# Causal-mask seeding of the score banks split into 64×64 TensorE tiles, with a re-laid mask constant

A Trainium2 kernel in raw Bass, reviewed for correctness before it was run.

## The reference

~~~python
import numpy as np
import jax
import jax.numpy as jnp
def _softmax(x, axis=-1):
    return jax.nn.softmax(x, axis=axis)
def _gelu(x):
    return jax.nn.gelu(x, approximate=True)
def _silu(x):
    return jax.nn.silu(x)
def _sigmoid(x):
    return jax.nn.sigmoid(x)
def _layernorm(x, axis=-1, eps=1e-05):
    m = jnp.mean(x, axis=axis, keepdims=True)
    v = jnp.var(x, axis=axis, keepdims=True)
    return (x - m) / jnp.sqrt(v + eps)
def _scatter_add(tgt, idx, src, axis=0):
    return tgt.at[idx].add(src)
def _segment_sum(src, seg, n):
    return jax.ops.segment_sum(src, seg, n)
kernel_name = 'mk_prb_d1_jaxref_r8_0a79ff'
def setup_inputs(seed: int=0):
    np.random.seed(seed)
    _w = jnp.asarray
    def _L0_attn_setup():
        import jax, jax.numpy as jnp
        import numpy as np
        D_MODEL = 128
        N_HEADS = 16
        D_HEAD = 64
        LAMBDA_INIT = 0.8
        key = jax.random.key(seed)
        ks = jax.random.split(key, 6)
        B, S = (2, 256)
        std = 0.02
        x = jax.random.normal(ks[0], (B, S, D_MODEL), dtype=jnp.float32)
        Wq = jax.random.normal(ks[1], (D_MODEL, 2 * N_HEADS * D_HEAD), dtype=jnp.float32) * std
        Wk = jax.random.normal(ks[2], (D_MODEL, 2 * N_HEADS * D_HEAD), dtype=jnp.float32) * std
        Wv = jax.random.normal(ks[3], (D_MODEL, 2 * N_HEADS * D_HEAD), dtype=jnp.float32) * std
        Wo = jax.random.normal(ks[4], (N_HEADS * D_HEAD, D_MODEL), dtype=jnp.float32) * std
        lq1 = jnp.zeros((D_HEAD,), dtype=jnp.float32)
        lk1 = jnp.zeros((D_HEAD,), dtype=jnp.float32)
        lq2 = jnp.zeros((D_HEAD,), dtype=jnp.float32)
        lk2 = jnp.zeros((D_HEAD,), dtype=jnp.float32)
        return {'x': x, 'Wq': Wq, 'Wk': Wk, 'Wv': Wv, 'Wo': Wo, 'lq1': lq1, 'lk1': lk1, 'lq2': lq2, 'lk2': lk2}
    _L0_attn_in = _L0_attn_setup()
    def _L0_ffn_setup():
        import jax, jax.numpy as jnp
        import numpy as np
        T, Z, D_DIM = (8, 256, 128)
        N_EXP, P_SLOT, H = (64, 32, 128)
        LN_EPS = 1e-05
        key = jax.random.key(seed)
        k = jax.random.split(key, 5)
        s = 0.02
        return {'x': jax.random.normal(k[0], (T, Z, D_DIM), dtype=jnp.float32), 'phi_w': jax.random.normal(k[1], (N_EXP * P_SLOT, D_DIM), dtype=jnp.float32) * s, 'phi_b': jax.random.normal(k[2], (N_EXP * P_SLOT,), dtype=jnp.float32) * s, 'expert_w': jax.random.normal(k[3], (N_EXP, D_DIM, H), dtype=jnp.float32) * s, 'expert_b': jax.random.normal(k[4], (N_EXP, H), dtype=jnp.float32) * s}
    _L0_ffn_in = _L0_ffn_setup()
    _d = {'L0_attn_x': _L0_attn_in['x'], 'L0_attn_Wq': _L0_attn_in['Wq'], 'L0_attn_Wk': _L0_attn_in['Wk'], 'L0_attn_Wv': _L0_attn_in['Wv'], 'L0_attn_Wo': _L0_attn_in['Wo'], 'L0_attn_lq1': _L0_attn_in['lq1'], 'L0_attn_lk1': _L0_attn_in['lk1'], 'L0_attn_lq2': _L0_attn_in['lq2'], 'L0_attn_lk2': _L0_attn_in['lk2'], 'L0_ffn_phi_w': _L0_ffn_in['phi_w'], 'L0_ffn_phi_b': _L0_ffn_in['phi_b'], 'L0_ffn_expert_w': _L0_ffn_in['expert_w'], 'L0_ffn_expert_b': _L0_ffn_in['expert_b']}
    _x0 = _d['L0_attn_x']
    _d['L0_attn_x'] = jax.random.normal(jax.random.fold_in(jax.random.key(seed), 1), (16, 256, 128), dtype=_x0.dtype)
    del _x0
    return _d
def reference(L0_attn_x, L0_attn_Wq, L0_attn_Wk, L0_attn_Wv, L0_attn_Wo, L0_attn_lq1, L0_attn_lk1, L0_attn_lq2, L0_attn_lk2, L0_ffn_phi_w, L0_ffn_phi_b, L0_ffn_expert_w, L0_ffn_expert_b):
    def _L0_attn_ref(x, Wq, Wk, Wv, Wo, lq1, lk1, lq2, lk2):
        import jax, jax.numpy as jnp
        import numpy as np
        D_MODEL = 128
        N_HEADS = 16
        D_HEAD = 64
        LAMBDA_INIT = 0.8
        B, S, D = x.shape
        h, dh = (N_HEADS, D_HEAD)
        q = (x @ Wq).reshape(B, S, 2, h, dh)
        k = (x @ Wk).reshape(B, S, 2, h, dh)
        v = (x @ Wv).reshape(B, S, 2, h, dh)
        q1, q2 = (q[:, :, 0], q[:, :, 1])
        k1, k2 = (k[:, :, 0], k[:, :, 1])
        v1, v2 = (v[:, :, 0], v[:, :, 1])
        scale = 1.0 / jnp.sqrt(jnp.asarray(dh, dtype=x.dtype))
        lam = jnp.exp(jnp.dot(lq1, lk1)) - jnp.exp(jnp.dot(lq2, lk2)) + LAMBDA_INIT
        causal = jnp.tril(jnp.ones((S, S), dtype=bool))
        neg_inf = jnp.asarray(-1e+30, dtype=x.dtype)
        s1 = jnp.einsum('bshd,bthd->bhst', q1, k1) * scale
        s2 = jnp.einsum('bshd,bthd->bhst', q2, k2) * scale
        s1 = jnp.where(causal, s1, neg_inf)
        s2 = jnp.where(causal, s2, neg_inf)
        a1 = jax.nn.softmax(s1, axis=-1)
        a2 = jax.nn.softmax(s2, axis=-1)
        o = jnp.einsum('bhst,bthd->bshd', a1, v1) - lam * jnp.einsum('bhst,bthd->bshd', a2, v2)
        o = o.reshape(B, S, h * dh) * (1.0 - LAMBDA_INIT)
        return o @ Wo
    def _L0_ffn_ref(x, phi_w, phi_b, expert_w, expert_b):
        import jax, jax.numpy as jnp
        import numpy as np
        T, Z, D_DIM = (8, 256, 128)
        N_EXP, P_SLOT, H = (64, 32, 128)
        LN_EPS = 1e-05
        t, z, d = x.shape
        n = expert_w.shape[0]
        p = phi_w.shape[0] // n
        logits = (jnp.einsum('tzd,ed->tze', x, phi_w) + phi_b).reshape(t, z, n, p)
        D = jax.nn.softmax(logits, axis=3)
        C = jax.nn.softmax(logits, axis=2)
        X_tilde = jnp.einsum('tznp,tzd->npd', D, x)
        X_tilde = jnp.clip(X_tilde, -33000.0, 65000.0)
        mu = jnp.mean(X_tilde, axis=-1, keepdims=True)
        var = jnp.mean(jnp.square(X_tilde - mu), axis=-1, keepdims=True)
        X_tilde = (X_tilde - mu) * jax.lax.rsqrt(var + LN_EPS)
        X_tilde = jnp.tanh(X_tilde)
        Y_tilde = jnp.einsum('npd,ndH->npH', X_tilde, expert_w) + expert_b[:, None, :]
        Y = jnp.einsum('tznp,npH->tzH', C, Y_tilde)
        return Y
    x = L0_attn_x
    xn = _layernorm(x, axis=-1)
    x = x + _L0_attn_ref(xn, L0_attn_Wq, L0_attn_Wk, L0_attn_Wv, L0_attn_Wo, L0_attn_lq1, L0_attn_lk1, L0_attn_lq2, L0_attn_lk2) + _L0_ffn_ref(xn, L0_ffn_phi_w, L0_ffn_phi_b, L0_ffn_expert_w, L0_ffn_expert_b)
    return x
_drawn_inputs = setup_inputs
def setup_inputs(seed=0):
    import zlib
    import numpy as np
    out = dict(_drawn_inputs(seed))
    spreads = {'L0_attn_lq1': (0.0, 2.0),
     'L0_attn_lk1': (0.0, 2.0),
     'L0_attn_lq2': (0.0, 0.8),
     'L0_attn_lk2': (0.0, 0.8)}
    factors = {'L0_attn_Wq': 8.0,
     'L0_attn_Wk': 8.0,
     'L0_attn_Wv': 8.0,
     'L0_attn_Wo': 8.0,
     'L0_ffn_phi_b': 64.0,
     'L0_ffn_phi_w': 8.0,
     'L0_ffn_expert_w': 8.0,
     'L0_ffn_expert_b': 55.394}
    for name, (base, spread) in spreads.items():
        noise = np.random.default_rng([zlib.crc32(name.encode()), seed]).standard_normal(out[name].shape)
        drawn = base * np.exp(spread * noise) if base else spread * noise
        out[name] = jnp.asarray(drawn.astype(out[name].dtype))
    for name, factor in factors.items():
        out[name] = (out[name] * factor).astype(out[name].dtype)
    return out
~~~

## The kernel before

This version passed the check below.

Parts that the change does not touch are left out, as marked.

~~~python
from contextlib import ExitStack
import numpy as np
import concourse.bass as bass
from concourse import mybir
from concourse.alu_op_type import AluOpType as ALU
F32 = mybir.dt.float32
F32R = mybir.dt.float32r
BF16 = mybir.dt.bfloat16
ACT = mybir.ActivationFunctionType
AX = mybir.AxisListType
P = 128
NB, S, D = 16, 256, 128
NT = NB * S
NTT = NT // P
DH = 64
NH = 16
NHH = 2 * NH
G = 4
NG = NHH // G
GV = G * DH
NPAIR = NB // 2
PT = 2 * S
NU = NG * NPAIR
NV = 2 * NU
NE, NP_, NS_ = 64, 32, 2048
NST = NS_ // P
BK = 512
EB = BK // NP_
LAMBDA_INIT = 0.8
OUT_SCALE = 1.0 - LAMBDA_INIT
SCORE_SCALE = DH ** -0.5
EPS = 1e-5
MASKED = -1e30
ITER = NTT
# ... lines 35 to 39 left out
def f32(ap):
    return ap.bitcast(F32)
def product3(pe, out, w_hi, w_lo, m_hi, m_lo, start=True, stop=True):
    pe.matmul(out, w_hi, m_hi, start=start, stop=False, skip_group_check=True)
    pe.matmul(out, w_hi, m_lo, start=False, stop=False, skip_group_check=True)
    return pe.matmul(out, w_lo, m_hi, start=False, stop=stop, skip_group_check=True)
def group_view(w, g):
    return w.rearrange("p (s k r e d) -> k e p s r d", s=2, r=2, e=2, d=DH)[g // 2, g % 2]
def load_projections(eng, env, g):
    raw = env["a_raw"][:].rearrange("p (n s r d) -> p n s r d", n=2, s=2, r=2)
    for n, name in enumerate(("wq", "wk")):
        eng.dma_start(raw[:, n], group_view(env[name], g)).then_inc(env["a_raw_in"], 16)
def load_values(eng, env, g):
    eng.dma_start(env["v_raw"][:].rearrange("p (s r d) -> p s r d", s=2, r=2),
                  group_view(env["wv"], g)).then_inc(env["v_raw_in"], 16)
def load_output(eng, env, g):
    rows = env["wo"].rearrange("(k h r d) m -> k r h d m", h=2, r=2, d=DH)[g // 2, g % 2]
    for h in range(2):
        eng.dma_start(env["wo_raw"][h * DH:(h + 1) * DH, :], rows[h]).then_inc(env["wo_raw_in"], 16)
def value_halves(env):
    for n, scale in enumerate((OUT_SCALE, env["neg_lam"][:])):
        cols = slice(n * P, (n + 1) * P)
        yield scale, env["v_raw"][:, cols], [w[:, cols] for w in env["v_w"]]
def projections_high(nc, act, env, g):
# ... lines 64 to 73 left out
def values_low(nc, dve, env, g):
    for n, (scale, src, dst) in enumerate(value_halves(env)):
        dve.wait_ge(env["v_hi"], 2 * g + n + 1)
        nc.vector.scalar_tensor_tensor(out=dst[1], in0=src, scalar=scale, in1=f32(dst[0]), op0=ALU.mult,
# ... lines 78 to 85 left out
def setup_phase(nc, env):
    NBANK = 6
    with ExitStack() as ctx:
        def sb(name, shape, dt=F32):
            return ctx.enter_context(nc.sbuf_tensor(name, shape, dt))
        def sem(name):
            return ctx.enter_context(nc.semaphore(name))
        phi_w = sb("phi_w", [P, NST, D])
        lqk = sb("lqk", [P, 4, DH])
        lprod = sb("lprod", [P, 2, DH])
        ldot = sb("ldot", [P, 2])
        lexp = sb("lexp", [P, 2])
# ... lines 98 to 105 left out
        ps = ctx.enter_context(nc.psum_tensor("ps_setup", [P, NBANK, BK], F32))
        x_loaded = [sem(f"x_loaded{c}") for c in range(4)]
        loaded = {n: sem("loaded_" + n) for n in ("phi", "l")}
        s_const = sem("s_const")
        job_done = sem("job_done")
        hi_out = sem("hi_out")
# ... lines 112 to 116 left out
        lam_exp = sem("lam_exp")
        ident, identb, mask = env["ident"], env["identb"], env["mask"]
        xT, phiT, x_sb, neg_lam = env["xT"], env["phiT"], env["xn"], env["neg_lam"]
        x_tiles = env["x"].rearrange("(t p) d -> p t d", p=P)
        QT = NTT // 4
        N_DVE = 5
        jobs = [("phi", i) for i in range(4)] + [("x", i) for i in range(8)]
        def parts(kind, i):
            return [t[:, i * BK:(i + 1) * BK] for t in (phiT if kind == "phi" else xT)]
        block = ctx.enter_context(nc.Block())
        @block.sync
        def _(sp):
            for c in (0, 2):
                sp.dma_start(x_sb[:, c * QT:(c + 1) * QT, :], x_tiles[:, c * QT:(c + 1) * QT, :]
                             ).then_inc(x_loaded[c], 16)
            for i, v in enumerate(("lq1", "lk1", "lq2", "lk2")):
                sp.dma_start(lqk[:, i, :], env[v].partition_broadcast(P)).then_inc(loaded["l"], 16)
            sp.dma_start(phi_w[:], env["phi_w"].rearrange("(t p) d -> p t d", p=P)).then_inc(loaded["phi"], 16)
            load_output(sp, env, 0)
            sp.dma_start(env["bias"][:], env["phi_b"].partition_broadcast(P)).then_inc(env["bias_in"], 16)
            for q in range(2):
                sp.wait_ge(hi_out, 4 + q + 1)
                sp.wait_ge(lo_out, 4 + q + 1)
                for h in range(2):
                    sp.dma_start(f32(env["xs"][q][h][:]), f32(xT[h][:, q * PT:(q + 1) * PT])
                                 ).then_inc(env["xs_in"][q], 16)
                if q == 0:
                    for h in range(2):
                        sp.dma_start(f32(env["fx"][h][:]), f32(xT[h][:, 0:P])).then_inc(env["fx_in"], 16)
        @block.gpsimd
        def _(pool):
            for t in (ident, identb):
                nc.gpsimd.memset(t[:], 0.0).then_inc(s_const, 1)
            nc.gpsimd.memset(mask[:], 0.0).then_inc(s_const, 1)
            pool.wait_ge(s_const, 3)
            for t in (ident, identb):
                nc.gpsimd.affine_select(out=t[:], in_=t[:], compare_op=ALU.not_equal, fill=1.0, base=0,
                                        pattern=[[-1, P]], channel_multiplier=1).then_inc(s_const, 1)
            nc.gpsimd.affine_select(out=mask[:], in_=mask[:], compare_op=ALU.is_ge, fill=MASKED, base=0,
                                    pattern=[[0, G], [-1, P]], channel_multiplier=1).then_inc(s_const, 1)
            nc.gpsimd.memset(env["o_acc"][:], 0.0)
            nc.gpsimd.memset(env["xt_acc"][:], 0.0)
        @block.scalar
        def _(act):
            for c in (1, 3):
                act.dma_start(x_sb[:, c * QT:(c + 1) * QT, :], x_tiles[:, c * QT:(c + 1) * QT, :]
                              ).then_inc(x_loaded[c], 16)
            load_projections(act, env, 0)
            load_values(act, env, 0)
            def take_hi(n):
                act.wait_ge(job_done, n + 1)
                nc.scalar.activation(parts(*jobs[n])[0], ps[:, n % NBANK, :], ACT.Copy).then_inc(hi_out, 1)
            act.wait_ge(ln_step, 1)
            nc.scalar.activation(root[:], var[:], ACT.Sqrt).then_inc(var_root, 1)
            act.wait_ge(lam_step, 2)
            nc.scalar.activation(lexp[:], ldot[:], ACT.Exp).then_inc(lam_exp, 1)
            for n in range(4):
                take_hi(n)
            projections_high(nc, act, env, 0)
            act.wait_ge(ln_step, 7)
            for t in range(4 * N_DVE, NTT):
                ins = nc.scalar.activation(x_sb[:, t, :], x_sb[:, t, :], ACT.Identity, bias=shift[:, t:t + 1],
                                           scale=rstd[:, t:t + 1])
                if t % 4 == 3:
                    ins.then_inc(xn_act, 1)
            for n in range(4, len(jobs)):
                take_hi(n)
            act.wait_ge(lam_step, 4)
            values_high(nc, act, env, 0)
            output_high(nc, act, env, 0)
        @block.vector
        def _(dve):
            for half in range(2):
                tiles = range(half * NTT // 2, (half + 1) * NTT // 2)
                for t in tiles:
                    if t % QT == 0:
# ... lines 193 to 202 left out
            nc.vector.tensor_reduce(ldot[:], lprod[:], AX.X, ALU.add).then_inc(lam_step, 1)
            dve.wait_ge(var_root, 1)
            nc.vector.reciprocal(quot[:], root[:]).then_inc(ln_step, 1)
            dve.wait_ge(ln_step, 2)
            nc.vector.tensor_tensor(quot[:], quot[:], var[:], ALU.mult).then_inc(ln_step, 1)
            dve.wait_ge(ln_step, 3)
            nc.vector.tensor_tensor(quot[:], quot[:], root[:], ALU.add).then_inc(ln_step, 1)
            dve.wait_ge(ln_step, 4)
            nc.vector.tensor_scalar(quot[:], quot[:], 0.5, None, ALU.mult).then_inc(ln_step, 1)
            dve.wait_ge(ln_step, 5)
            nc.vector.reciprocal(rstd[:], quot[:]).then_inc(ln_step, 1)
            dve.wait_ge(ln_step, 6)
            nc.vector.scalar_tensor_tensor(out=shift[:], in0=mv[:, :, 0], scalar=-1.0, in1=rstd[:], op0=ALU.mult,
                                           op1=ALU.mult).then_inc(ln_step, 1)
            for t in range(4 * N_DVE):
                ins = nc.vector.tensor_scalar(x_sb[:, t, :], x_sb[:, t, :], mv[:, t, 0:1], rstd[:, t:t + 1],
                                              ALU.subtract, ALU.mult)
                if t % 4 == 3:
                    ins.then_inc(xn_dve, 1)
            def take_lo(n):
                hi, lo = parts(*jobs[n])
                dve.wait_ge(hi_out, n + 1)
                nc.vector.tensor_tensor(lo, ps[:, n % NBANK, :], f32(hi), ALU.subtract).then_inc(lo_out, 1)
            for n in range(4):
                take_lo(n)
            projections_low(nc, dve, env, 0)
            dve.wait_ge(lam_exp, 1)
            nc.vector.tensor_tensor(lam[:], lexp[:, 0:1], lexp[:, 1:2], ALU.subtract).then_inc(lam_step, 1)
            dve.wait_ge(lam_step, 3)
            nc.vector.tensor_scalar(neg_lam[:], lam[:], LAMBDA_INIT, -OUT_SCALE, ALU.add, ALU.mult).then_inc(lam_step, 1)
            for n in range(4, len(jobs)):
                take_lo(n)
            values_low(nc, dve, env, 0)
            output_low(nc, dve, env, 0)
        @block.tensor
        def _(pe):
            pe.wait_ge(s_const, 6)
            for n, (kind, i) in enumerate(jobs):
                if n >= NBANK:
                    pe.wait_ge(hi_out, n - NBANK + 1)
                    pe.wait_ge(lo_out, n - NBANK + 1)
                if kind == "phi" and i == 0:
                    pe.wait_ge(loaded["phi"], 16)
                if kind == "x":
                    if i < N_DVE:
                        pe.wait_ge(xn_dve, i + 1)
                    else:
                        pe.wait_ge(xn_act, i - N_DVE + 1)
                for j in range(4):
                    src = phi_w if kind == "phi" else x_sb
                    mm = pe.transpose(ps[:, n % NBANK, j * P:(j + 1) * P], src[:, 4 * i + j, :], ident[:])
                mm.then_inc(job_done, 1)
def main_phase(nc, env):
    with ExitStack() as ctx:
        def sb(name, shape, dt=F32):
            return ctx.enter_context(nc.sbuf_tensor(name, shape, dt))
        def psum(name, banks):
            return ctx.enter_context(nc.psum_tensor(name, [P, banks, BK], F32))
        def sem(name):
            return ctx.enter_context(nc.semaphore(name))
        o_t = [sb(f"o_t{h}", [P, PT], F32R) for h in range(2)]
        qk = [sb(f"qk{q}", [P, 4, PT]) for q in range(2)]
        v_sb = [sb(f"v_sb{q}", [P, 4, GV]) for q in range(2)]
        e0 = [sb(f"e0{q}", [P, G, P]) for q in range(2)]
        e1 = [sb(f"e1{q}", [P, G, S]) for q in range(2)]
        pT = sb("pT", [P, 3, BK])
        neg_max = sb("neg_max", [P, 2, 2 * G])
        total = sb("total", [P, 2, 2 * G])
        inv = sb("inv", [P, 2, 2 * G])
        fxn = sb("fxn", [P, D])
        logit = sb("logit", [P, 2 * NS_])
        disp = sb("disp", [P, 2 * NS_])
        gmax = sb("gmax", [P, 4, EB])
# ... lines 276 to 278 left out
        c_run = sb("c_run", [P, BK])
        ps_tu, ps_s, ps_t, ps_o = psum("ps_tu", 2), psum("ps_s", 3), psum("ps_t", 2), psum("ps_o", 1)
        xs_in, fx_in, bias_in = env["xs_in"], env["fx_in"], env["bias_in"]
        fxn_in = sem("fxn_in")
# ... lines 283 to 286 left out
        qk_dve, qk_act, v_out, lg_out, xt_out, t_out, o_hi, o_lo, wo_out = (
            sem(n) for n in ("qk_dve", "qk_act", "v_out", "lg_out", "xt_out", "t_out", "o_hi", "o_lo", "wo_out"))
        max_done, exp_done, inv_done, norm_done = (sem(n) for n in ("max_done", "exp_done", "inv_done", "norm_done"))
        g_done, d_sub, d_exp, d_sum, d_inv, d_norm = (
            sem(n) for n in ("g_done", "d_sub", "d_exp", "d_sum", "d_inv", "d_norm"))
        m_bank, m_done, c_sub, c_exp, c_bank, c_sum = (
            sem(n) for n in ("m_bank", "m_done", "c_sub", "c_exp", "c_bank", "c_sum"))
        BANKS = (dict(v0=0, v1=1, wo=0, lg=1, xt=0),
# ... lines 295 to 298 left out
        SB = (1, 2, 0)
# ... lines 300 to 305 left out
        def back(it, j, n):
            return it + (j - n) // 4, (j - n) % 4
        ident, identb, mask = env["ident"], env["identb"], env["mask"]
        xT, phiT, o_acc, xt_acc = env["xT"], env["phiT"], env["o_acc"], env["xt_acc"]
        m_all, c_all = env["m_all"], env["c_all"]
        x_sb, xs, a_w, v_w, wo_w = env["xn"], env["xs"], env["a_w"], env["v_w"], env["wo_w"]
        fx, bias, c_dram = env["fx"], env["bias"], env["c_dram"]
        PER = NPAIR // 2
# ... lines 314 to 356 left out
                load_tile(it)
            for it in range(ITER):
                iteration(it, it % PER, it // PER)
            for n in range(4 * NTT - 6, 4 * NTT):
                store_weights(n // 4, n % 4)
            for r in range(2):
                for j in range(4):
                    sp.wait_ge(c_stored[r][j], 16 * (NTT // 2))
        @block.tensor
        def _(pe):
            last_use = {}
            def take_bank(b, by, count):
                if b in last_use:
                    wait(pe, *last_use[b])
                last_use[b] = (by, count)
                return ps_tu[:, b, :]
            def transposes(v, q, k):
                if k == 0:
                    pe.wait_ge(norm_done, v + 1)
                n = 3 * v + k
                bank = ps_t[:, (q + k) % 2, :]
                wait(pe, t_out, n - 1)
                for i in range(4):
                    if k == 2:
                        src = e1[q][:, slot_of(i), P:S]
                    elif i % 2 == 0:
                        src = e0[q][:, 2 * k + i // 2, :]
                    else:
                        src = e1[q][:, slot_of(2 * k + i // 2), 0:P]
                    mm = pe.transpose(bank[:, i * P:(i + 1) * P], src, ident[:])
                mm.then_inc(t_mm, 1)
            def scores(v, j, unit):
                b, q = j % 2, (j // 2) % 2
                if b == 0:
                    pe.wait_ge(qk_dve, 2 * (unit + 1))
                    pe.wait_ge(qk_act, 2 * (unit + 1))
                for n, k in enumerate(SB):
                    wait(pe, exp_done, 3 * (v - 1) + n + 1)
                    heads = G if k == 0 else 2
                    masked = ps_s[:, k, :].rearrange("p (h t) -> p h t", h=heads)
                    if k > 0:
                        masked = masked[:, :, P:S]
                    pe.matmul(masked, identb[:], mask[:, 0:heads, :], start=True, stop=False, skip_group_check=True)
                def head(i, tile):
                    rows, c0 = slice((i % 2) * DH, (i % 2 + 1) * DH), b * S
                    queries = qk[q][rows, i // 2, c0 + tile * P:c0 + (tile + 1) * P]
                    keys = qk[q][rows, 2 + i // 2, c0:c0 + (tile + 1) * P]
                    if tile == 0:
                        out = ps_s[:, 0, i * P:(i + 1) * P]
                    else:
                        out = ps_s[:, 1 + i % 2, (i // 2) * S:(i // 2 + 1) * S]
                    return pe.matmul(out, queries, keys, start=False, stop=True, skip_group_check=True)
                head(0, 1)
                head(1, 0)
                head(3, 0).then_inc(odd_half, 1)
                head(2, 1).then_inc(s_mm[1], 1)
                head(1, 1)
                head(3, 1).then_inc(s_mm[2], 1)
                pe.wait_ge(odd_half, v + 1)
                head(0, 0)
                head(2, 0).then_inc(s_mm[0], 1)
            def logits(t, j):
                pe.wait_ge(fx_in, 32 * (t + 1))
                out = take_bank(BANKS[j]["lg"], lg_out, 4 * t + j + 1)
                product3(pe, out, fx[0][:], fx[1][:], phiT[0][:, j * BK:(j + 1) * BK],
                         phiT[1][:, j * BK:(j + 1) * BK]).then_inc(lg_mm, 1)
            def dispatch(t, j):
                if j == 0:
                    pe.wait_ge(fxn_in, 16 * (t + 1))
                pe.wait_ge(d_norm, 4 * t + j + 1)
                out = take_bank(BANKS[j]["xt"], xt_out, 4 * t + j + 1)
                pe.matmul(out, fxn[:], bank_of(disp, t, j), start=True, stop=True).then_inc(xt_mm, 1)
            def output(v, j, unit):
                b, q = j % 2, (j // 2) % 2
                if b == 0:
                    pe.wait_ge(v_out, 2 * (unit + 1))
                    wait(pe, o_lo, unit)
                pe.wait_ge(t_out, 3 * (v + 1))
                for part in range(3):
                    for i in range(G) if part == 2 else (2 * part, 2 * part + 1):
                        rows, cols = slice((i % 2) * DH, (i % 2 + 1) * DH), slice(i * DH, (i + 1) * DH)
                        if part < 2:
                            mm = pe.matmul(ps_o[rows, 0, b * S:(b + 1) * S], v_sb[q][:, 2 * b, cols],
                                           pT[:, part, (i % 2) * S:(i % 2 + 1) * S],
                                           start=(b == 0 and part == 0), stop=False, skip_group_check=True)
                        else:
                            mm = pe.matmul(ps_o[rows, 0, b * S + P:(b + 1) * S], v_sb[q][:, 2 * b + 1, cols],
                                           pT[:, 2, i * P:(i + 1) * P], start=False, stop=(i >= G - 2),
                                           skip_group_check=True)
                mm.then_inc(av_mm, 1)
            def project(unit, q, g, i, b):
                if i == 0:
                    pe.wait_ge(env["a_hi"], g + 1)
                    pe.wait_ge(env["a_lo"], g + 1)
                    pe.wait_ge(xs_in[q], 32 * (unit // 2 + 1))
                out = take_bank(b, qk_dve if i < 2 else qk_act, 2 * unit + i % 2 + 1)
                product3(pe, out, a_w[0][:, i * P:(i + 1) * P], a_w[1][:, i * P:(i + 1) * P],
                         xs[q][0][:], xs[q][1][:]).then_inc(qk_mm, 1)
            def make_v(unit, q, g, half, b):
                if half == 0:
                    pe.wait_ge(env["v_hi"], 2 * (g + 1))
                    pe.wait_ge(env["v_lo"], 2 * (g + 1))
                out = take_bank(b, v_out, 2 * unit + half + 1)
                for i in range(2):
                    w = slice((2 * half + i) * P, (2 * half + i + 1) * P)
                    mm = product3(pe, out[:, i * GV:(i + 1) * GV], xs[q][0][:, w], xs[q][1][:, w], v_w[0][:], v_w[1][:])
                mm.then_inc(v_mm, 1)
# ... lines 464 to 470 left out
            def step(it, j, g, kk):
# ... lines 472 to 477 left out
                if j % 2 == 1:
                    def qk_part(i):
                        if live(unit + 1, NU):
                            project(unit + 1, (j // 2 + 1) % 2, g + 1 if (kk, j) == (PER - 1, 3) else g, i, use[f"p{i}"])
                    turn(0)
                    qk_part(0)
# ... lines 484 to 487 left out
                    qk_part(3)
                else:
                    turn(0)
                    if live(unit, NU):
# ... lines 492 to 496 left out
                    if live(unit - 2, NU):
                        times_wo(unit - 2, g - 1 if kk == 0 else g, use["wo"])
                if live(v, NV):
                    scores(v, j, unit)
# ... lines 501 to 510 left out
        def _(act):
# ... lines 512 to 516 left out
            def softmax_exp(v, j):
                q = j % 2
                wait(act, t_mm, 3 * (v - 1))
                wait(act, inv_done, v - 1)
                for n, k in enumerate(SB):
                    act.wait_ge(max_done, 3 * v + n + 1)
                    heads, width = (G, P) if k == 0 else (2, S)
                    for i in range(heads):
                        h = i if k == 0 else 2 * (k - 1) + i
                        c = h if k == 0 else G + h
                        dst = e0[q][:, h, :] if k == 0 else e1[q][:, h, :]
                        ins = nc.scalar.activation(dst, ps_s[:, k, i * width:(i + 1) * width], ACT.Exp,
                                                   bias=neg_max[:, q, c:c + 1], accum_out=total[:, q, c:c + 1])
                    ins.then_inc(exp_done, 1)
            def take_v(unit, j, half):
                if live(unit, NU):
                    act.wait_ge(v_mm, 2 * unit + half + 1)
                    wait(act, av_mm, 2 * (unit - 1))
                    nc.scalar.activation(v_sb[(j // 2) % 2][:, 2 * half:2 * half + 2, :],
                                         ps_tu[:, BANKS[j][f"v{half}"], :].rearrange("p (t n) -> p t n", t=2),
                                         ACT.Copy).then_inc(v_out, 1)
            def take_keys(unit, q, i, b):
                act.wait_ge(qk_mm, G * unit + i + 1)
                nc.scalar.activation(qk[q][:, i, :], ps_tu[:, b, :], ACT.Copy).then_inc(qk_act, 1)
            def step(it, j, g, kk):
                v = 4 * it + j
                unit = 2 * it + j // 2
                if j % 2 == 0:
# ... lines 545 to 552 left out
                    transposed_out(v - 2, j % 2, 2)
                else:
                    for k in range(3):
                        transposed_out(v - 2, j % 2, k)
# ... lines 557 to 584 left out
        def _(dve):
            def bank_max(v, j):
                q = j % 2
                for n, k in enumerate(SB):
                    dve.wait_ge(s_mm[k], v + 1)
                    if n == 0:
                        wait(dve, exp_done, 3 * (v - 1))
                    heads = G if k == 0 else 2
                    c = 0 if k == 0 else G + 2 * (k - 1)
                    nc.vector.tensor_reduce(neg_max[:, q, c:c + heads],
                                            ps_s[:, k, :].rearrange("p (h t) -> p h t", h=heads),
                                            AX.X, ALU.max, negate=True).then_inc(max_done, 1)
            def take_queries(unit, q, i, b):
                dve.wait_ge(qk_mm, G * unit + i + 1)
# ... lines 599 to 610 left out
            def inverse(v, q):
                if live(v, NV):
                    dve.wait_ge(exp_done, 3 * v + 3)
                    wait(dve, norm_done, v - 1)
                    nc.vector.reciprocal(inv[:, q, :], total[:, q, :]).then_inc(inv_done, 1)
# ... lines 616 to 630 left out
            def slot_max(t, j):
                if live(t, NTT) and j > 0:
                    wait(dve, m_bank, 3 * t + j - 1)
                    wait(dve, m_done, t)
                    before = bank_of(logit, t, 0) if j == 1 else m_run[:]
                    nc.vector.tensor_tensor(m_run[:], before, bank_of(logit, t, j), ALU.max).then_inc(m_bank, 1)
            def slot_max_end(t):
# ... lines 638 to 661 left out
            def step(it, j, g, kk):
# ... lines 663 to 665 left out
                if j % 2 == 1:
# ... lines 667 to 673 left out
                    if live(g, NG) and (kk, j) == (0, 3) and g > 0:
                        output_low(nc, dve, env, g)
                else:
                    if live(unit - 2, NU):
                        dve.wait_ge(o_hi, unit - 1)
# ... lines 679 to 703 left out
            run(step)
        @block.gpsimd
        def _(pool):
            def step(it, j, g, kk):
                v = 4 * it + j
                t, jj = back(it, j, 1)
                if live(t, NTT):
                    pool.wait_ge(g_done, 4 * t + jj + 1)
                    wait(pool, xt_mm, 4 * (t - 2) + jj + 1)
                    nc.gpsimd.tensor_tensor(by_expert(bank_of(disp, t, jj)), by_expert(bank_of(logit, t, jj)),
                                            gmax[:, jj, :].unsqueeze(2).to_broadcast([P, EB, NP_]),
                                            ALU.subtract).then_inc(d_sub, 1)
# ... lines 716 to 723 left out
                if live(t, NTT) and jj > 0:
# ... lines 725 to 727 left out
                    so_far = bank_of(logit, t, 0) if jj == 1 else c_run[:]
                    nc.gpsimd.tensor_tensor(c_run[:], so_far, bank_of(logit, t, jj), ALU.add).then_inc(c_bank, 1)
                t, jj = back(it, j, 2)
                if live(t, NTT):
# ... lines 732 to 736 left out
                if live(t, NTT):
                    pool.wait_ge(m_done, t + 1)
                    bank = by_expert(bank_of(logit, t, jj))
                    nc.gpsimd.tensor_tensor(bank, bank, m_all[:, t % 2 * NP_:(t % 2 + 1) * NP_].unsqueeze(1)
                                            .to_broadcast([P, EB, NP_]), ALU.subtract).then_inc(c_sub, 1)
            run(step)
def experts_phase(nc, env):
    with ExitStack() as ctx:
        def sb(name, shape, dt=F32):
            return ctx.enter_context(nc.sbuf_tensor(name, shape, dt))
        def sem(name):
            return ctx.enter_context(nc.semaphore(name))
# ... lines 749 to 756 left out
        ps = ctx.enter_context(nc.psum_tensor("ps_e", [P, 8, BK], F32))
# ... lines 758 to 764 left out
        NQ = NST // 4
        NL = NTT // 4
        NDVE = NST // 2
# ... lines 768 to 779 left out
        def _(act):
# ... lines 781 to 789 left out
            for c in range(NQ):
                part = xslot[:, 4 * c:4 * c + 4, :]
                if 4 * c < NDVE:
                    act.wait_ge(xhat, c + 1)
                    nc.scalar.activation(part, part, ACT.Tanh).then_inc(th, 1)
                else:
                    for t in range(4 * c, 4 * c + 4):
                        ins = nc.scalar.activation(xslot[:, t, :], xslot[:, t, :], ACT.Tanh, bias=shift[:, t:t + 1],
# ... lines 798 to 802 left out
            for c in range(NQ):
                act.wait_ge(y_out, c + 1)
                part = slice(4 * c, 4 * c + 4)
                nc.scalar.activation(y_t[0][:, part, :], eb[:, part, :], ACT.Copy).then_inc(y_hi, 1)
        @block.gpsimd
        def _(pool):
            pool.wait_ge(inv_done, 1)
            nc.gpsimd.tensor_copy(c_inv[:, :, 1, :], c_inv[:, :, 0, :]).then_inc(inv_copies, 1)
        @block.vector
        def _(dve):
# ... lines 813 to 845 left out
            for c in range(NQ + 1):
                if c < NQ:
                    dve.wait_ge(y_mm, c + 1)
                    part = slice(4 * c, 4 * c + 4)
                    nc.vector.tensor_tensor(eb[:, part, :], ps[:, 4 + c, :].rearrange("p (t h) -> p t h", t=4),
                                            eb[:, part, :], ALU.add).then_inc(y_out, 1)
                if c > 0:
                    dve.wait_ge(y_hi, c)
                    part = slice(4 * c - 4, 4 * c)
                    nc.vector.tensor_tensor(y_t[1][:, part, :], eb[:, part, :], f32(y_t[0][:, part, :]), ALU.subtract)
        @block.tensor
        def _(pe):
# ... lines 858 to 879 left out
            for t in range(NST):
                if t % 4 == 0:
                    pe.wait_ge(xh_out, t // 4 + 1)
                for r in range(4):
                    mm = pe.matmul(ps[NP_ * r:NP_ * (r + 1), 4 + t // 4, (t % 4) * P:(t % 4 + 1) * P],
                                   xhT[:, t * P + NP_ * r:t * P + NP_ * (r + 1)], ew[:, 4 * t + r, :],
                                   start=True, stop=True, skip_group_check=True)
                if t % 4 == 3:
                    mm.then_inc(y_mm, 1)
# ... lines 889 to 893 left out
def combine_phase(nc, env):
    with ExitStack() as ctx:
        def sb(name, shape, dt=F32):
            return ctx.enter_context(nc.sbuf_tensor(name, shape, dt))
        def psum(name, banks):
            return ctx.enter_context(nc.psum_tensor(name, [P, banks, BK], F32))
        def sem(name):
            return ctx.enter_context(nc.semaphore(name))
        RL = 4
        R = 6
        LAG = 4
        NC = NST * NPAIR
# ... lines 906 to 918 left out
        NB_ = len(c_back)
# ... lines 920 to 923 left out
        def _(sp):
# ... lines 925 to 938 left out
            for q in range(2):
                sp.wait_ge(stored[q], 16 * NPAIR // 2)
        @block.gpsimd
        def _(pool):
            for n in range(NC):
                if n % 4 < 3:
                    pool.wait_ge(c_high, n + 1)
                    wait(pool, y_mm, n - R + 1)
                    nc.gpsimd.tensor_tensor(c_lo[:, n % R, :], cT[:, n % R, :], f32(c_hi[:, n % R, :]),
                                            ALU.subtract).then_inc(low_pool, 1)
        @block.tensor
        def _(pe):
# ... lines 951 to 965 left out
            def mix(n):
                p, st = divmod(n, NST)
                pe.wait_ge(c_high, n + 1)
                if n % 4 < 3:
                    pe.wait_ge(low_pool, 3 * (n // 4) + n % 4 + 1)
                else:
                    pe.wait_ge(low_dve, n // 4 + 1)
                if st == 0:
# ... lines 974 to 1019 left out
                    add_x(p - 1)
            low(NC - 1)
            finish(NPAIR - 1)
            add_x(NPAIR - 1)
def shared_buffers(nc, ctx, env):
    def sb(name, shape, dt=F32):
        return ctx.enter_context(nc.sbuf_tensor(name, shape, dt))
    env["xs"] = [[sb(f"xs{q}{h}", [P, PT], F32R) for h in range(2)] for q in range(2)]
    env["a_raw"] = sb("a_raw", [P, G * P])
    env["v_raw"] = sb("v_raw", [P, GV])
    env["wo_raw"] = sb("wo_raw", [P, D])
    env["a_w"] = [sb(f"a_w{h}", [P, G * P], F32R) for h in range(2)]
    env["v_w"] = [sb(f"v_w{h}", [P, GV], F32R) for h in range(2)]
    env["wo_w"] = [sb(f"wo_w{h}", [P, D], F32R) for h in range(2)]
    env["fx"] = [sb(f"fx{h}", [P, P], F32R) for h in range(2)]
    env["bias"] = sb("bias", [P, NS_])
    env["neg_lam"] = sb("neg_lam", [P, 1])
    env["xn"] = sb("xn", [P, NTT, D])
    env["xT"] = [sb(f"xT{h}", [P, NT], F32R) for h in range(2)]
    env["phiT"] = [sb(f"phiT{h}", [P, NS_], F32R) for h in range(2)]
def build(nc, x, wq, wk, wv, wo, lq1, lk1, lq2, lk2, phi_w, phi_b, expert_w, expert_b, out):
    with ExitStack() as ctx:
        def sb(name, shape, dt=F32):
            return ctx.enter_context(nc.sbuf_tensor(name, shape, dt))
        env = dict(x=x.rearrange("b s d -> (b s) d"), wq=wq, wk=wk, wv=wv, wo=wo, lq1=lq1, lk1=lk1, lq2=lq2, lk2=lk2,
                   phi_w=phi_w, phi_b=phi_b, expert_w=expert_w, expert_b=expert_b,
                   out=out.rearrange("b s d -> (b s) d"))
        def sem(name):
            return ctx.enter_context(nc.semaphore(name))
        for name in ("a_raw_in", "v_raw_in", "wo_raw_in", "a_hi", "a_lo", "v_hi", "v_lo", "wo_hi", "wo_lo", "fx_in",
                     "bias_in"):
            env[name] = sem(name)
        env["xs_in"] = [sem("xs_in0"), sem("xs_in1")]
        env["c_dram"] = nc.dram_tensor("c_scratch", [NTT, 4, P, BK], F32, kind="Internal").ap()
        env["ident"] = sb("ident", [P, P])
        env["identb"] = sb("identb", [P, P], BF16)
        env["mask"] = sb("mask", [P, G, P], BF16)
        env["o_acc"] = sb("o_acc", [P, NT])
        env["xt_acc"] = sb("xt_acc", [P, NS_])
        env["m_all"] = sb("m_all", [P, 2 * NP_])
        env["c_all"] = sb("c_all", [P, NTT * NP_])
        with ExitStack() as inner:
            shared_buffers(nc, inner, env)
            setup_phase(nc, env)
            main_phase(nc, env)
        env["y_t"] = [sb(f"y_t{h}", [P, NST, D], F32R) for h in range(2)]
        env["c_invT"] = sb("c_invT", [P, NT])
        env["c_back"] = [sb(f"c_back{q}", [P, 4, BK]) for q in range(3)]
        env["c_back_in"] = [sem(f"c_back_in{q}") for q in range(3)]
        experts_phase(nc, env)
        combine_phase(nc, env)
_INS = ["L0_attn_x", "L0_attn_Wq", "L0_attn_Wk", "L0_attn_Wv", "L0_attn_Wo", "L0_attn_lq1", "L0_attn_lk1",
        "L0_attn_lq2", "L0_attn_lk2", "L0_ffn_phi_w", "L0_ffn_phi_b", "L0_ffn_expert_w", "L0_ffn_expert_b"]
def kernel(**inputs):
    import concourse.bacc as bacc
    from concourse.bass_utils import run_bass_kernel_spmd as run
    nc = bacc.Bacc("TRN2", target_bir_lowering=False, num_devices=1)
    arrays, args = {}, []
    for name in _INS:
        a = np.ascontiguousarray(inputs[name])
        arrays[f"in_{name}"] = a
        args.append(nc.dram_tensor(f"in_{name}", a.shape, mybir.dt.from_np(a.dtype), kind="ExternalInput").ap())
    out = nc.dram_tensor("out_dram", (NB, S, D), F32, kind="ExternalOutput").ap()
    build(nc, *args, out)
    r = run(nc, [arrays], core_ids=[0])
    return r.results[0]["out_dram"]
~~~

## The change

Each score bank is seeded with the causal mask by an identity matmul before the heads accumulate their scores onto it. The change replaces the three full-array seeding matmuls with six matmuls of 64 rows by 64 columns, so that the ones for banks 1 and 2 can run side by side in the array. The mask constant holds both query halves on both partition halves, so either row tile can produce either half of the queries. Each bank is seeded from the row tile that its first heads also use, so the existing `odd_half` wait remains the only crossing of row tiles in a bank within one trip.

~~~diff
--- before.py
+++ after.py
@@ -151,10 +151,13 @@
             pool.wait_ge(s_const, 3)
             for t in (ident, identb):
                 nc.gpsimd.affine_select(out=t[:], in_=t[:], compare_op=ALU.not_equal, fill=1.0, base=0,
                                         pattern=[[-1, P]], channel_multiplier=1).then_inc(s_const, 1)
-            nc.gpsimd.affine_select(out=mask[:], in_=mask[:], compare_op=ALU.is_ge, fill=MASKED, base=0,
-                                    pattern=[[0, G], [-1, P]], channel_multiplier=1).then_inc(s_const, 1)
+            for r in range(2):
+                for half in range(2):
+                    part = mask[r * DH:(r + 1) * DH, half]
+                    nc.gpsimd.affine_select(out=part, in_=part, compare_op=ALU.is_ge, fill=MASKED, base=half * DH,
+                                            pattern=[[0, G], [-1, P]], channel_multiplier=1).then_inc(s_const, 1)
             nc.gpsimd.memset(env["o_acc"][:], 0.0)
             nc.gpsimd.memset(env["xt_acc"][:], 0.0)
         @block.scalar
         def _(act):
@@ -235,9 +238,9 @@
             values_low(nc, dve, env, 0)
             output_low(nc, dve, env, 0)
         @block.tensor
         def _(pe):
-            pe.wait_ge(s_const, 6)
+            pe.wait_ge(s_const, 9)
             for n, (kind, i) in enumerate(jobs):
                 if n >= NBANK:
                     pe.wait_ge(hi_out, n - NBANK + 1)
                     pe.wait_ge(lo_out, n - NBANK + 1)
@@ -389,15 +392,17 @@
                 b, q = j % 2, (j // 2) % 2
                 if b == 0:
                     pe.wait_ge(qk_dve, 2 * (unit + 1))
                     pe.wait_ge(qk_act, 2 * (unit + 1))
-                for n, k in enumerate(SB):
-                    wait(pe, exp_done, 3 * (v - 1) + n + 1)
-                    heads = G if k == 0 else 2
-                    masked = ps_s[:, k, :].rearrange("p (h t) -> p h t", h=heads)
+                for k, r, half in ((1, 0, 0), (2, 1, 0), (1, 0, 1), (2, 1, 1), (0, 1, 0), (0, 1, 1)):
+                    if half == 0:
+                        wait(pe, exp_done, 3 * (v - 1) + SB.index(k) + 1)
+                    heads, rows, here = G if k == 0 else 2, slice(r * DH, (r + 1) * DH), slice(half * DH, (half + 1) * DH)
+                    masked = ps_s[here, k, :].rearrange("p (h t) -> p h t", h=heads)
                     if k > 0:
                         masked = masked[:, :, P:S]
-                    pe.matmul(masked, identb[:], mask[:, 0:heads, :], start=True, stop=False, skip_group_check=True)
+                    pe.matmul(masked, identb[rows, rows], mask[rows, half, 0:heads, :], start=True, stop=False,
+                              skip_group_check=True)
                 def head(i, tile):
                     rows, c0 = slice((i % 2) * DH, (i % 2 + 1) * DH), b * S
                     queries = qk[q][rows, i // 2, c0 + tile * P:c0 + (tile + 1) * P]
                     keys = qk[q][rows, 2 + i // 2, c0:c0 + (tile + 1) * P]
@@ -1052,9 +1057,9 @@
         env["xs_in"] = [sem("xs_in0"), sem("xs_in1")]
         env["c_dram"] = nc.dram_tensor("c_scratch", [NTT, 4, P, BK], F32, kind="Internal").ap()
         env["ident"] = sb("ident", [P, P])
         env["identb"] = sb("identb", [P, P], BF16)
-        env["mask"] = sb("mask", [P, G, P], BF16)
+        env["mask"] = sb("mask", [P, 2, G, P], BF16)
         env["o_acc"] = sb("o_acc", [P, NT])
         env["xt_acc"] = sb("xt_acc", [P, NS_])
         env["m_all"] = sb("m_all", [P, 2 * NP_])
         env["c_all"] = sb("c_all", [P, NTT * NP_])
~~~

## The check

The check is the build for the chip, then a run in the instruction-level simulator with its race detector on. The run must end, and the outputs must be finite and agree with the reference within bounds. The ways it can end:

A. it passes
B. a data race: two accesses to the same memory (SBUF, PSUM or DRAM) that nothing orders, a PSUM bank conflict among them
C. a semaphore race: a wait that different increments can meet, or an increment or clear that is not ordered with a wait and can change what the wait sees
D. deadlock or hang: instructions wait on each other for ever, whether the build finds the cycle, the simulator stops, or the run times out
E. NaN or inf turns up in an output or on the way
F. wrong values: finite, but they differ from the reference by more than the check allows
G. a read of memory that was never written or still holds another tile's data, or an access out of bounds
H. the build refuses the kernel: no space, an operand or instruction that the hardware rules do not allow, or a check of the builder such as low-precision accumulation
I. the chip stops the program with an error

## The review, before the run

**Row tiles sharing a bank (highest risk).** The Trainium skill's PSUM page says that TensorE writes from different row tiles must not meet in one bank and quadrant.
- Bank 1 gets (1,0,0) and (1,0,1), then `head(0, 1)` and `head(2, 1)`. All use rows 0–63.
- Bank 2 gets (2,1,0) and (2,1,1), then `head(1, 1)` and `head(3, 1)`. All use rows 64–127.
- Bank 0 gets (0,1,0) and (0,1,1), then `head(1, 0)` and `head(3, 0)`, all on rows 64–127. Heads 0 and 2 on rows 0–63 follow `pe.wait_ge(odd_half, v + 1)`, which `head(3, 0)` raises.

No bank changes row tile without a wait. The two halves of one bank are different column tiles on disjoint partitions. `output` already does the same with `ps_o[rows, 0, ...]`. Each 64×128 head on the row tile that seeded its bank overlaps both mask tiles of its bank in the array, so it follows them.

**Reuse of a bank across trips.** `SB.index(k)` gives 0, 1, 2 for banks 1, 2, 0, so the waits are 3(v-1)+1, +2 and +3, the same as before. They are issued at `half == 0`, and the second half comes later on the same queue. At v=0 the counts are -2, -1 and 0, so nothing needs waiting for. For bank 0, `exp_done` at 3v shows that the previous trip's `head(2, 0)` was consumed before row tile 64 writes there. The waits keep their order and add no new dependency, so there is no cycle.

**Accumulate bits.** `start=True` with 64 output partitions clears two quadrants of the bank. Half 0 clears quadrants 0–1 and half 1 clears 2–3, so neither destroys the other. `output` already depends on this: its `start` on partitions 64–127 must not clear what heads 0 and 2 accumulate on 0–63. For k>0, columns 0–127 of each head stay clear and are overwritten, while columns `P:S` are added to, as before.

**Mask contents.** The output at partition half·64+m is `mask[r*64+m, half, h, t]`. With `base=half * DH` it keeps 0 where half·64+m−t ≥ 0, which is the causal row. This needs the channel of `affine_select` to count from the operand's first partition. If it were the absolute partition, the r=1 copies would be 64 rows off, and banks 2 and 0 would admit future keys. The Trainium skill's page on DVE state counts engine channels from each instruction's start partition. That is stated for another engine, but it points the same way. No line of the kernel settles it for GpSimd, so this place deserves the least trust.

**s_const.** Three memsets, two identity selects and four mask selects make 9, and `pe.wait_ge(s_const, 9)` matches. All increments come from one engine. Every select follows `pool.wait_ge(s_const, 3)`, and the four mask regions are disjoint. The memset of `mask[:]` covers the enlarged tensor, so nothing is read unwritten.

**SBUF space.** The mask grows from 1 KiB to 2 KiB per partition. In the main phase:
- the outer buffers come to about 31.7 KB;
- the shared buffers come to about 93.7 KB;
- the visible main buffers come to about 82.9 KB;
- the three hidden lines presumably hold `m_run` and two small statistics, about 2.6 KB.

The total is near 210.9 KB. The Trainium skill's SBUF page leaves about 208 KiB, or 212,992 bytes, so it fits with about 2 KB to spare. That is tight, but the hidden lines would have to be far larger than their names suggest.

**Shapes and legality.** `identb[rows, rows]` is a 64×64 identity block. Weights and moving operand share a start partition of 0 or 64, and outputs start at 0 or 64. The free size is 512 or 256. Both operands are bf16 with fp32 PSUM output, as before.

**Numerics.** Each mask element is still one product with 1.0, so the seed values are unchanged.

**Consumers.** `s_mm[1]`, `s_mm[2]` and `s_mm[0]` still sit on the last writer of each bank, so `bank_max` and `softmax_exp` keep their ordering.

Chances: A 80%, B 5%, C 1%, D 1%, E 1%, F 7%, G 1%, H 3%, I 1%.

Forecast: A.

## The result

The version failed with a data race.

~~~text
RaceCondition: Serialization hazard (Pool instruction with Q7 core 4 reading SBUF partitions 64-79 then Pool instruction with Q7 core 0 reading SBUF partitions 64-79): the earlier instruction is Pool instruction #10 and engine Pool is only synchronized with Pool instructions through #7 when the current instruction issues; two Q7 cores both reading, or both writing, the same 16 SBUF partitions at the same time can corrupt data and hang the Pool engine (seen on trn2 hardware). Make the Pool engine wait for the earlier instruction's completion before it issues the current one.
Earlier instruction:
I-81 :  PL TensorScalarAffineSelect out=[dt.bfloat16@identb_set:[[128, 128], [1, 128]]] in=[R[Pool_val_1065353216_82], dt.bfloat16@identb_set:[[128, 128], [1, 128]]] base=0 pattern=[[-1, 128]] channel_multiplier=1 compare_op=AluOpType.not_equal fill_value=nan  update:S[s_const]++1
Current instruction:
I-90 :  PL TensorScalarAffineSelect out=[dt.bfloat16@mask_set+65536:[[1024, 64], [1, 512]]] in=[R[Pool_val_-246811958_91], dt.bfloat16@mask_set+65536:[[1024, 64], [1, 512]]] base=0 pattern=[[0, 4], [-1, 128]] channel_multiplier=1 compare_op=AluOpType.is_ge fill_value=nan  update:S[s_const]++1
~~~

## The repair

A later version passed the same check. Against the failing version:

~~~diff
--- before.py
+++ after.py
@@ -148,21 +148,23 @@
             for t in (ident, identb):
                 nc.gpsimd.memset(t[:], 0.0).then_inc(s_const, 1)
             nc.gpsimd.memset(mask[:], 0.0).then_inc(s_const, 1)
             pool.wait_ge(s_const, 3)
             for t in (ident, identb):
                 nc.gpsimd.affine_select(out=t[:], in_=t[:], compare_op=ALU.not_equal, fill=1.0, base=0,
                                         pattern=[[-1, P]], channel_multiplier=1).then_inc(s_const, 1)
             for r in range(2):
                 for half in range(2):
+                    pool.wait_ge(s_const, 5 + 2 * r + half)
                     part = mask[r * DH:(r + 1) * DH, half]
                     nc.gpsimd.affine_select(out=part, in_=part, compare_op=ALU.is_ge, fill=MASKED, base=half * DH,
                                             pattern=[[0, G], [-1, P]], channel_multiplier=1).then_inc(s_const, 1)
+            pool.wait_ge(s_const, 9)
             nc.gpsimd.memset(env["o_acc"][:], 0.0)
             nc.gpsimd.memset(env["xt_acc"][:], 0.0)
         @block.scalar
         def _(act):
             for c in (1, 3):
                 act.dma_start(x_sb[:, c * QT:(c + 1) * QT, :], x_tiles[:, c * QT:(c + 1) * QT, :]
                               ).then_inc(x_loaded[c], 16)
             load_projections(act, env, 0)
             load_values(act, env, 0)
~~~

## Which parts matter

Each of these was run through the same check:

- only the part of the repair at lines 157 to 157 (from `part = mask[r * DH:(r + 1) * DH, half]`) of the failing version: failed with a data race ("RaceCondition: Serialization hazard (Pool instruction with Q7 core 0 writing SBUF partitions 64-79 then Pool instruction with Q7 core 4 writing SBUF partitions 64-79): the earlier instruction is Pool instruction #14 and engine Pool is only synchronized with Pool instructions through #13 when the current instruction issues; two Q7 cores both reading, or both writing, the same 16 SBUF partitions at the same time can corrupt data and hang the Pool engine (seen on trn2 hardware). Make the Pool engine wait for the earlier instruction's completion before it is")
- only the part of the repair at lines 160 to 160 (from `nc.gpsimd.memset(env["o_acc"][:], 0.0)`) of the failing version: failed with a data race, as before

## Why

The fault is in the setup code on the Pool queue: two of the four new mask selects start at partition 64 and are issued with no wait behind selects that span all 128 partitions.

The current instruction in the message writes `mask_set+65536` with access pattern `[[1024, 64], [1, 512]]`. One partition of `mask` now holds 2·4·128 = 1024 elements, so 65536 is 64 rows of 1024. The `half = 1` block would add 512. This is therefore the trip `r = 1`, `half = 0` of `part = mask[r * DH:(r + 1) * DH, half]`.

The earlier instruction is the `affine_select` on `identb`, over 128 partitions. The message puts core 4 on partitions 64-79 for it. For the 64-partition select that starts at partition 64, the message puts core 0 on partitions 64-79. By those two readings the cores are dealt out from the operand's first partition, so the work on partitions 64-79 moves from core 4 to core 0.

Nothing holds core 0 back. The last Pool wait is `pool.wait_ge(s_const, 3)`, which covers only the three memsets. Core 0 can finish its shares of the identity selects and of the two `r = 0` mask selects, which lie on partitions 0-15, and begin on 64-79 while core 4 is still reading 64-79 of `identb`. The two operands are different buffers. The rule concerns two cores on the same 16 partitions, not the same bytes.

The version before was clean on this point. Every Pool instruction in that block covered all 128 partitions, so each core kept its own 16. The two `r = 0` selects start at partition 0 and do not shift the cores either.

The second place is after the loop. `nc.gpsimd.memset(env["o_acc"][:], 0.0)` spans 128 partitions again, so core 4 writes 64-79 while core 0 may still be writing there for the last mask select.

The repair has two parts, and the runs show that neither passes alone.
- `pool.wait_ge(s_const, 5 + 2 * r + half)` asks, in each trip, for exactly the number of increments issued so far: 5, 6, 7, 8. Each select thus waits for every earlier one. With this part alone the race moved to core 0 writing and then core 4 writing 64-79. There Pool was synchronized to one instruction before the earlier one. That fits the last mask select, which no wait had yet covered, followed by the `o_acc` memset.
- `pool.wait_ge(s_const, 9)` covers that last select. Alone it failed as before, since it comes after the first conflict.

Together they cure the fault. They are real waits for completion, which is what the message asks for. No run shows whether the waits for 5, 6 and 8 are each needed.

The 64×64 seeding matmuls, `SB.index(k)`, the `pe.wait_ge(s_const, 9)` on the tensor queue and the larger `mask` are unchanged in the version that passed, so none of them had to be mended. That pass also shows that the mask values are right in the simulator.

The evidence does not settle how the tool numbers Pool instructions. It also does not settle how cores are dealt out for start partitions other than 0 and 64.

## On a chip

Yes, it may do harm: the tool message says that two Q7 cores both reading, or both writing, the same 16 partitions at once can corrupt data and hang the Pool engine, "seen on trn2 hardware". Here that could spoil `identb`, `mask` or the zeroed accumulators, or stop setup. This rests on the tool message alone; no run on a chip is shown, and how often the cores would really overlap is unknown.

## The review in hindsight

The review missed the fault. The step that stopped short, though each of its statements is true, is: "All increments come from one engine. Every select follows `pool.wait_ge(s_const, 3)`, and the four mask regions are disjoint." It treated the Pool queue as one ordered worker and took disjoint bytes as proof of safety. It did not ask which Q7 core serves which partitions. Those cores are not held in step from one Pool instruction to the next, and the tool's rule is about partitions, not bytes.

The review was close. It saw that the mask needs channels to be counted from the operand's first partition, and it said "this place deserves the least trust". It followed that only to the mask values, which came out right. By the tool message the cores are counted in the same way, which places core 0 on partition 64 for the `r = 1` selects, beside full-span selects where core 4 serves that partition.

The code showed the warning signs. `mask[r * DH:(r + 1) * DH, half]` with `r = 1` is the only Pool operand printed in this block that does not start at partition 0. No wait stands between it and the `identb` select before it, or the `o_acc` memset after it. The rule that two cores reading the same partitions already conflict is stated plainly only in the tool message. A suspicion was within reach, though certainty was harder. The matmul, semaphore-count and mask-value analysis held up.

## What to carry to other kernels

When a GpSimd instruction is cut down to a slice that starts above partition 0, work out which Q7 core serves each 16 partitions in it and in every Pool instruction before and after that no wait separates from it. If the assignment shifts, make Pool wait for the completion of every earlier instruction that put a different core on those partitions, on entering the shifted slices and again on leaving them; the runs here show that one side alone still races. Disjoint buffers and a single queue do not close the question, because the conflict is over partitions, and two reads are enough.
